# A change to a kernel

A Trainium2 kernel in raw Bass. Each change is traced through the code before it is run; then its result is given, and at the end why.

## The inputs

From the reference program:

~~~python
kernel_name = 'mk_seq_preln_d2_jaxref_r8_26b24a'
~~~

The reference program's inputs, by name, type and shape:

~~~text
L0_attn_x: float32 [2, 1024, 128]
L0_attn_ln_scale: float32 [128]
L0_attn_ln_bias: float32 [128]
L0_attn_Wq: float32 [128, 1024]
L0_attn_Wkv: float32 [128, 512]
L0_attn_qn_scale: float32 [64]
L0_attn_qn_bias: float32 [64]
L0_attn_kn_scale: float32 [64]
L0_attn_kn_bias: float32 [64]
L0_attn_Wout: float32 [1024, 128]
L0_ffn_W1: float32 [8, 128, 512]
L0_ffn_b1: float32 [8, 512]
L0_ffn_W2: float32 [8, 512, 128]
L0_ffn_b2: float32 [8, 128]
L0_ffn_Wr: float32 [128, 8]
L0_ffn_br: float32 [8]
L0_ffn_gamma: float32 [128]
L0_ffn_beta: float32 [128]
L1_attn_key_in: float32 [256, 4, 128]
L1_attn_value_in: float32 [256, 4, 128]
L1_attn_ln_g: float32 [128]
L1_attn_ln_b: float32 [128]
L1_attn_Wu: float32 [256, 128]
L1_attn_bu: float32 [256]
L1_attn_Wv: float32 [256, 128]
L1_attn_bv: float32 [256]
L1_attn_Wb: float32 [128, 128]
L1_attn_bb: float32 [128]
L1_attn_qqw: float32 [128]
L1_attn_qqb: float32 [128]
L1_attn_qkw: float32 [128]
L1_attn_qkb: float32 [128]
L1_attn_lqw: float32 [128]
L1_attn_lqb: float32 [128]
L1_attn_lkw: float32 [128]
L1_attn_lkb: float32 [128]
L1_attn_Wo: float32 [128, 256]
L1_attn_bo: float32 [128]
L1_attn_w_rel: float32 [127]
L1_ffn_w_gate: int32 [384, 128]
L1_ffn_w_up: int32 [384, 128]
L1_ffn_w_down: int32 [128, 384]
~~~

## The kernel

This version passes the check below. Parts that the changes do not touch are left out, as marked.

~~~python
from contextlib import ExitStack
import numpy as np
import concourse.bass as bass
from concourse import mybir
F32 = mybir.dt.float32
F32R = mybir.dt.float32r
I32 = mybir.dt.int32
U32 = mybir.dt.uint32
ALU = mybir.AluOpType
ACT = mybir.ActivationFunctionType
AX_X = mybir.AxisListType.X
P = 128
BATCH, SEQ, DIM = 2, 1024, 128
TILES = SEQ // P
HEADS, GROUPS, DH = 16, 4, 64
# ... lines 16 to 18 left out
EXPERTS, HID, TOP = 8, 512, 2
FT = HID // P
EH, S = 256, 128
# ... lines 22 to 29 left out
QB = 2 * P
WIDE = PAIRS * QB
SLOTS = GROUPS * SEQ // QB
LAG = 5
ADDED = 5
ADDS = ADDED + 1
K_AT, V_AT, Q_AT, U_AT = 0, KV, 2 * KV, 2 * KV + INNER
PROJ = U_AT + INNER
LOG_EXP = 6
T = 4
CW = T * P
CHUNKS = BATCH * TILES // T
PAIRED = [0, 2, 1, 3]
LNS = 4 * CHUNKS
EARLY = TILES // T
# ... lines 45 to 55 left out
def build(nc, a, turn, out):
    with ExitStack() as ctx:
        def sb(name, shape, dt=F32, where=ctx):
            return where.enter_context(nc.sbuf_tensor(name, shape, dt))
        def sem(name):
            return ctx.enter_context(nc.semaphore(name))
        psum = ctx.enter_context(nc.psum_tensor("psum", [P, 4096], F32))
# ... lines 63 to 68 left out
        wr = sb("wr", [P, EXPERTS])
        br = sb("br", [1, EXPERTS])
        lng = sb("lng", [P, 1])
        lnb = sb("lnb", [P, 1])
        uvb_bias = sb("uvb_bias", [P, UVB // P])
        qk_cols = sb("qk_cols", [P, 4])
        ones_square = sb("ones_square", [P, P])
        bo = sb("bo", [P, DIM])
        rel = sb("rel", [P, 3])
        wproj = sb("wproj", [P, PROJ])
        xnt = sb("xnt", [P, BATCH, SEQ])
        ysum = sb("ysum", [P, CHUNKS])
        router = sb("router", [1, BATCH, 8, EXPERTS])
# ... lines 82 to 90 stand in the diff
        second = rest(nc, a, x, ident, wt, psum, sb, sem, out, shared, turn)
        block = ctx.enter_context(nc.Block())
        @block.sync
        def _(sp):
            first[0](sp)
            second[0](sp)
        @block.gpsimd
        def _(pool):
            first[1](pool)
# ... lines 100 to 106 stand in the diff
            second[3](act)
        @block.vector
        def _(dve):
            first[4](dve)
            second[4](dve)
def up_weights(wproj):
    return wproj[:, 0:TOP * HID].rearrange("p (k f) -> p k f", f=HID)
def down_weights(wproj):
    return wproj[:, TOP * HID:2 * TOP * HID].rearrange("p (k t d) -> p k t d", t=FT, d=DIM)
def first_layer(nc, a, xv, x, ident, wt, psum, sb, sem, c):
    with ExitStack() as own:
        def mine(name, shape, dt=F32):
# ... lines 119 to 124 stand in the diff
        wout = mine("wout", [P, HEADS // 2, DIM])
        vecs = mine("vecs", [P, 4, DH])
        cross = mine("cross", [P, 4, DH])
# ... lines 128 to 134 left out
        st = mine("st", [P, BATCH, 3, TILES])
# ... lines 136 to 138 left out
        eps = mine("eps", [P, 1])
        ql = mine("ql", [P, HEADS // 2, SEQ], F32R)
        kh = mine("kh", [P, GROUPS, SEQ], F32R)
# ... lines 142 to 157 stand in the diff
        u_kept_at = [spare(3 + i).rearrange("p (h d) -> p h d", d=DH) for i in range(2)]
        qn = [spare(5 + i) for i in range(2)]
        folding = spare(6).rearrange("p (h d) -> p h d", d=DH)
        xn = [(spare(7), xnt[:, 1, :])[b].rearrange("p (j d) -> p j d", d=DIM) for b in range(BATCH)]
        raw = work[:, 0:W_TILES * P]
        rawi = work[:, W_TILES * P:W_TILES * P + (W_TILES - W_GATE) * P].bitcast(I32)
        diagonal = rinv[:, 0:P]
        x_in = [sem(f"x_in{b}") for b in range(BATCH)]
# ... lines 166 to 184 left out
        xn_made = [sem(f"xn_made{b}") for b in range(BATCH)]
        xn_turned = sem("xn_turned")
# ... lines 187 to 223 left out
        pool_added = sem("pool_added")
        pv_made = sem("pv_made")
# ... lines 226 to 228 left out
        rinv_made = sem("rinv_made")
        fix_made = sem("fix_made")
        ot_made = sem("ot_made")
# ... lines 232 to 237 stand in the diff
        exp0_made = sem("exp0_made")
        exp0_w = sem("exp0_w")
        chosen0_made = sem("chosen0_made")
        wv0_made = sem("wv0_made")
        small = [(c["gamma"][:, :], everywhere(a["L0_ffn_gamma"])), (c["beta"][:, :], everywhere(a["L0_ffn_beta"])),
                 (c["wr"][:, :], a["L0_ffn_Wr"]), (c["br"][:, :], row(a["L0_ffn_br"])),
# ... lines 244 to 253 left out
        def banks(first, n):
            return psum[:, first * 512:(first + n) * 512]
# ... lines 256 to 263 left out
        scores = banks(0, 2)
# ... lines 265 to 267 left out
        LAST = BATCH * SLOTS - 1
        def sums_of(n):
            return banks(5, 1) if n == LAST else sums
        def rows(h):
# ... lines 272 to 274 left out
        def queries(t, m):
            at, g = place(m)
            return t[:, PAIRS * g:PAIRS * (g + 1), at * QB:(at + 1) * QB]
        def sync_part(sp):
            for h in range(2):
                sp.dma_start(x[:, 0, h * T:(h + 1) * T], xv[0][:, h * T:(h + 1) * T]).then_inc(x_in[0], 16)
            sp.dma_start(wproj[:, K_AT:K_AT + KV], a["L0_attn_Wkv"][:, 0:KV]).then_inc(wkv_in, 16)
            sp.dma_start(wproj[:, V_AT:V_AT + KV], a["L0_attn_Wkv"][:, KV:2 * KV]).then_inc(wkv_in, 16)
            sp.dma_start(wproj[:, Q_AT:Q_AT + INNER], a["L0_attn_Wq"]).then_inc(wq_in, 16)
# ... lines 284 to 294 left out
            for b in range(BATCH):
                for m in range(SLOTS):
                    n = SLOTS * b + m
                    at, g = place(m)
                    sp.wait_ge(ql_made, TILES * b + 2 * at + 2)
# ... lines 300 to 314 left out
        def gpsimd_part(pool):
            steps = [0]
            def link(ins):
                steps[0] += 1
                ins.then_inc(pool_step, 1)
                pool.wait_ge(pool_step, steps[0])
# ... lines 321 to 414 left out
        def tensor_part(pe):
# ... lines 416 to 439 left out
            def turn_keys(b, s):
# ... lines 441 to 449 left out
                for g in range(GROUPS):
                    for j in range(2):
                        at = g * QB + j * P
# ... lines 453 to 494 left out
            def unit_scores(n, k):
                b, m = divmod(n, SLOTS)
                at, g = place(m)
# ... lines 498 to 530 left out
            def tile_values(n, kt):
# ... lines 532 to 541 left out
                last.then_inc(pv_made, 1)
            def add_up(n):
# ... lines 544 to 548 left out
                for k, term in enumerate(terms):
                    if k == len(terms) - 1:
                        pe.wait_ge(pool_added, ADDS * (n + 1))
# ... lines 552 to 555 left out
            def project_out(n):
# ... lines 557 to 559 left out
                for t in range(2):
                    for hp in range(PAIRS):
                        for s in range(2):
                            at = hp * QB + t * P + s * DH
# ... lines 564 to 566 left out
            def attention(b, end):
                for ph in range(LAG + 1, end):
# ... lines 569 to 575 left out
                    m, k = divmod(ph, 4)
                    if m < SLOTS:
                        unit_scores(SLOTS * b + m, 2 * k + 1)
                    m, k = divmod(ph - LAG - 1, 4)
                    if 0 <= m < SLOTS:
                        tile_values(SLOTS * b + m, 2 * k)
                        tile_values(SLOTS * b + m, 2 * k + 1)
                    m, k = divmod(ph - LAG - 5, 4)
# ... lines 584 to 589 stand in the diff
                    if ph == 4 * SLOTS:
# ... lines 591 to 598 stand in the diff
                        last.then_inc(logits0_made, 1)
            def early_unit(b, w):
                unit_scores(SLOTS * b + w // 8, w % 8)
# ... lines 602 to 667 left out
            folded(1, 2)
            norms(1, 3)
            turn_queries(1, 1)
# ... lines 671 to 677 stand in the diff
            act.dma_start(aln_s[:, :], column(a["L0_attn_ln_scale"])).then_inc(aln_in, 16)
            act.dma_start(aln_b[:, :], column(a["L0_attn_ln_bias"])).then_inc(aln_in, 16)
            act.add_instruction(mybir.InstLoadActFuncSet(name=nc.get_next_instruction_name(), act_func_set_id=LOG_EXP, ins=[], outs=[]))
            def keep_x(b, first, end):
                act.activation(xnt[:, b, first * P:end * P], banks(0, 2)[:, first * P:end * P], ACT.Identity,
# ... lines 683 to 689 left out
            def keep_values(b, s):
                act.wait_ge(k_projected, 2 * (STEPS * b + s) + 2)
                act.activation(vb[:, :, 2 * s:2 * s + 2, :], kv_at(b, s)[1].rearrange("p (j g d) -> p g j d", j=2, d=DH), ACT.Copy).then_inc(v_made, 1)
# ... lines 693 to 699 left out
            def high_keys(b, s):
                n = STEPS * b + s
                act.wait_ge(k_turned, n + 1)
                act.activation(kh[:, :, s * QB:(s + 1) * QB], k_turn_at.rearrange("p (g q) -> p g q", g=GROUPS), ACT.Copy).then_inc(kh_made, 1)
# ... lines 704 to 709 left out
            def keep_folded(b, j):
# ... lines 711 to 714 left out
                act.activation(u_kept_at[j % 2].rearrange("p h d -> p (h d)"), u_at, ACT.Copy).then_inc(u_kept, 1)
# ... lines 716 to 729 left out
            def keep_w(first, end):
                act.activation(wt[:, first * P:end * P], banks(0, 2), ACT.Copy).then_inc(w_kept, 1)
            def exps(n, kt):
                b, m = divmod(n, SLOTS)
                if m:
                    act.wait_ge(pv_made, TILES * (n - 1) + kt + 1)
                    if kt <= ADDED:
                        act.wait_ge(pool_added, ADDS * (n - 1) + max(kt, 1))
                    else:
                        act.wait_ge(tail_made, 2 * (n - b))
                for h in range(2):
                    act.wait_ge(key_scored, 2 * (TILES * n + kt) + h + 1)
                    act.activation(pt[kt][:, h, :], key_scores[kt % 2][h], ACT.Exp).then_inc(exp_made, 1)
            def keep_out(n):
                act.wait_ge(pv_made, TILES * (n + 1))
                if n:
                    act.wait_ge(y_made, n)
                act.activation(ot, outp, ACT.Copy).then_inc(out_kept, 1)
# ... lines 748 to 764 left out
            def attention(b, end):
                for ph in range(LAG, end):
# ... lines 767 to 774 left out
                    if 0 <= ph - 4 * (SLOTS - 4) < TILES:
                        j = ph - 4 * (SLOTS - 4)
# ... lines 777 to 779 left out
                    m, k = divmod(ph - LAG, 4)
                    if m < SLOTS and ph > LAG:
                        exps(SLOTS * b + m, 2 * k)
                        exps(SLOTS * b + m, 2 * k + 1)
                    if b == 0 and ph == 4 * SLOTS + 1:
# ... lines 785 to 799 stand in the diff
            keep_x(0, 0, T)
            act.wait_ge(xn_turned, 2)
# ... lines 802 to 838 left out
            act.wait_ge(pv_made, TILES * (SLOTS - 1) + 2)
            act.wait_ge(pool_added, ADDS * (SLOTS - 1) + 1)
# ... lines 841 to 874 left out
        def vector_part(dve):
            steps, route = [0], [0]
            def link(ins):
                steps[0] += 1
                ins.then_inc(dve_step, 1)
                dve.wait_ge(dve_step, steps[0])
# ... lines 881 to 907 left out
            def shifts():
# ... lines 909 to 915 left out
                dve.tensor_reduce(q_bias[:, 0:1], diagonal, AX_X, ALU.add).then_inc(shift_made, 1)
            def first_sums():
                dve.wait_ge(scaled_made, 1)
                dve.tensor_reduce(firsts[:, 0, :], folding, AX_X, ALU.add).then_inc(firsts_made, 1)
            def first_columns():
                dve.wait_ge(scaled_made, 2)
                dve.tensor_copy(firsts[:, 1, :], wproj[:, U_AT:U_AT + INNER].rearrange("p (h d) -> p h d", d=DH)[:, :, 0]).then_inc(firsts_made, 1)
# ... lines 923 to 926 left out
            def sum_keys(b, s):
# ... lines 928 to 932 left out
                dve.tensor_reduce(key_sums(b, s)[0], ksq[s % 2].rearrange("p (h d) -> p h d", d=DH), AX_X, ALU.add).then_inc(ksum_made, 1)
            def normal_keys(b, s):
                n = STEPS * b + s
                dve.wait_ge(k_guess, n + 1)
                total, t = key_sums(b, s)
# ... lines 938 to 945 left out
            def low_keys(b, s):
                n = STEPS * b + s
                dve.wait_ge(kh_made, n + 1)
                at = slice(s * QB, (s + 1) * QB)
                dve.tensor_tensor(kl[:, :, at], k_turn_at.rearrange("p (g q) -> p g q", g=GROUPS), kh[:, :, at].bitcast(F32), ALU.subtract)\
                   .then_inc(kl_made, 1)
            def sum_queries(b, j):
# ... lines 953 to 956 left out
                dve.tensor_reduce(q_rate[:, j % 2, 0, :], qsq.rearrange("p (h d) -> p h d", d=DH), AX_X, ALU.add).then_inc(qsum_made, 1)
            def low_queries(b, j):
                n = TILES * b + j
                dve.wait_ge(qh_made, n + 1)
                at = slice(j * P, (j + 1) * P)
                dve.scalar_tensor_tensor(out=ql[:, :, at], in0=q_turn_at.rearrange("p (h q) -> p h q", q=P), scalar=q_bias[:, 0:1],
                                         in1=qh[:, :, at].bitcast(F32), op0=ALU.add, op1=ALU.subtract).then_inc(ql_made, 1)
            def largest(n, k):
# ... lines 965 to 969 left out
                if half:
# ... lines 971 to 975 left out
                    dve.tensor_reduce(nmx[n % 2][:, pair, :], to.rearrange("p f h -> p h f"), AX_X, ALU.min).then_inc(max_made, 1)
            def add_tail(n, h):
                b, m = divmod(n, SLOTS)
                dve.wait_ge(exp_made, 2 * TILES * (n + 1))
                if m:
                    dve.wait_ge(pool_added, ADDS * n)
                dve.tensor_tensor(tail[:, h, :], pt[TILES - 2][:, h, :], pt[TILES - 1][:, h, :], ALU.add).then_inc(tail_made, 1)
            def route_link(ins):
# ... lines 984 to 989 stand in the diff
                dve.wait_ge(logits0_made, 1)
                route_link(dve.scalar_tensor_tensor(out=r[:, 0, :], in0=scores[0:1, 0:EXPERTS], scalar=1.0 / SEQ, in1=c["br"][:, :],
                                                    op0=ALU.mult, op1=ALU.add))
                route_link(dve.tensor_reduce(wv[:, 0, 3:4], r[:, 0, :], AX_X, ALU.max))
                dve.tensor_scalar(r[:, 1, :], r[:, 0, :], wv[:, 0, 3:4], None, ALU.subtract).then_inc(shifted0, 1)
            def choose_experts():
                r = router[:, 0, :, :]
                dve.wait_ge(exp0_made, 1)
                route_link(dve.reciprocal(wv[:, 0, 2:3], wv[:, 0, 2:3]))
                route_link(dve.tensor_scalar(r[:, 3, :], r[:, 2, :], wv[:, 0, 2:3], None, ALU.mult))
                route_link(dve.max(r[:, 4, :], r[:, 3, :]))
                dve.max_index(chosen[:, 0, :], r[:, 4, :], r[:, 3, :]).then_inc(chosen0_made, 1)
                dve.tensor_tensor(r[:, 5, 0:1], r[:, 4, 1:2], r[:, 4, 0:1], ALU.subtract).then_inc(shifted0, 1)
            def weights_of_chosen():
                r = router[:, 0, :, :]
                dve.wait_ge(exp0_w, 1)
                route_link(dve.tensor_scalar(r[:, 6, 1:2], r[:, 6, 0:1], 1.0, None, ALU.add))
                route_link(dve.reciprocal(wv[:, 0, 0:1], r[:, 6, 1:2]))
                dve.tensor_tensor(wv[:, 0, 1:2], wv[:, 0, 0:1], r[:, 6, 0:1], ALU.mult).then_inc(wv0_made, 1)
            def correct(n, step):
# ... lines 1010 to 1012 left out
                else:
                    dve.wait_ge(fix_made, 2 * n + 1)
                    dve.scalar_tensor_tensor(out=sums_of(n), in0=sums_of(n), scalar=2.0, in1=rinv, op0=ALU.subtract, op1=ALU.mult).then_inc(fix_made, 1)
# ... lines 1016 to 1019 left out
            def add(n):
                b, m = divmod(n, SLOTS)
                at = x[:, b, 2 * place(m)[0]:2 * place(m)[0] + 2, :]
# ... lines 1023 to 1025 left out
                dve.tensor_tensor(at, at, sums_of(n)[:, 0:QB].rearrange("p (t d) -> p t d", d=DIM), ALU.subtract).then_inc(x_added, 1)
# ... lines 1027 to 1040 left out
            def attention(b, end):
                for ph in range(LAG + 1, end):
# ... lines 1043 to 1061 left out
                    if 0 <= ph - 4 * 5 < TILES:
                        dve.bn_stats(stats[:, ph - 4 * 5, :], x[:, 1 - b, ph - 4 * 5, :]).then_inc(x_stats, 1)
                    if ph == 4 * 7:
                        dve.wait_ge(x_stats, TILES * (b + 1))
                        aggregate(0, TILES)
                        if b == 0:
# ... lines 1068 to 1079 stand in the diff
            variances(0)
            crosses()
            dve.wait_ge(wkv_in, 32)
# ... lines 1083 to 1114 left out
            dve.wait_ge(pv_made, TILES * (SLOTS - 1) + 3)
            dve.wait_ge(pool_added, ADDS * (SLOTS - 1) + 2)
# ... lines 1117 to 1143 left out
        return sync_part, gpsimd_part, tensor_part, scalar_part, vector_part
def rest(nc, a, x, ident, wt, psum, sb, sem, out, c, turn):
    gamma, beta, bo, ones, br, wr = c["gamma"], c["beta"], c["bo"], c["ones_square"], c["br"], c["wr"]
# ... lines 1147 to 1154 stand in the diff
        minus = mine("minus", [P, CHUNKS, T])
# ... lines 1156 to 1175 stand in the diff
        pool_step = sem("pool_step2")
        var_made = sem("var2_made")
        inv_made = sem("inv_made")
        rows_made = sem("rows_made")
        rows_turned = sem("rows_turned")
        rows_kept = sem("rows_kept")
        logits_made = sem("logits_made")
        shifted = sem("shifted")
# ... lines 1184 to 1194 stand in the diff
        gelu_made = sem("gelu_made")
        beta_added = c["beta_added"]
        ffn_made = sem("ffn_made")
# ... lines 1198 to 1217 left out
        UP = TOP * FT
        IN = UVB // P
        ROWS_1 = CHUNKS - EARLY
        ROWS_2 = ROWS_1 + CHUNKS
        def batch_half(ch):
            return ch // 2, ch % 2
# ... lines 1224 to 1228 left out
        def turned(ch):
            return c["xnt"][:, 0, ch * CW:(ch + 1) * CW] if ch < EARLY else turned1[:, ch - EARLY, :]
        def wide(m):
            return psum[:, (m % 4) * CW:(m % 4 + 1) * CW]
        def by_token(m):
            return psum[:, (4 + m % 2) * CW:(5 + m % 2) * CW]
        def aside(b):
            return other(0) if b else by_token(0)
# ... lines 1237 to 1239 left out
        def other(m):
            return psum[:, (6 + m % 2) * CW:(7 + m % 2) * CW]
# ... lines 1242 to 1244 left out
        def wait_wide(pe, m):
# ... lines 1246 to 1248 left out
            if m < FIRST_IN:
                pe.wait_ge(gelu_made, m + 1)
# ... lines 1251 to 1256 left out
        def wait_by_token(pe, m):
            if m >= 2:
                pe.wait_ge(token_out, m - 1)
        OTHER = ([("rows", n) for n in range(ROWS_2)]
                 + [("turned_q", 0), ("dots", 0), ("turned_q", 1), ("dots", 1)]
                 + [("rows", n) for n in range(ROWS_2, ROWS_2 + CHUNKS)])
        def wait_other(pe, m):
# ... lines 1264 to 1266 left out
            if kind == "rows":
                pe.wait_ge(rows_kept, n + 1)
# ... lines 1269 to 1272 left out
        def sync_part(sp):
            sp.wait_ge(chosen_made, 1)
            es = [sp.value_load(chosen[0:1, 1, k:k + 1], min_val=0, max_val=EXPERTS - 1) for k in range(TOP)]
            for k, e in enumerate(es):
                sp.dma_start(w1s[1][:, k, :], a["L0_ffn_W1"][bass.ds(e, 1), :, :].rearrange("e d f -> d (e f)")).then_inc(up_in[1], 16)
            for k, e in enumerate(es):
                sp.dma_start(b1s[:, 1, k, :], a["L0_ffn_b1"][bass.ds(e, 1), :].rearrange("e (t f) -> f (e t)", f=P), allow_slow_non_contiguous=True).then_inc(b1_in[1], 16)
            for k, e in enumerate(es):
                sp.dma_start(w2s[1][:, k, :, :], a["L0_ffn_W2"][bass.ds(e, 1), :, :].rearrange("e (t f) d -> f (e t) d", f=P)).then_inc(down_in[1], 16)
                sp.dma_start(b2s[:, 1, k, :], a["L0_ffn_b2"][bass.ds(e, 1), :]).then_inc(down_in[1], 16)
# ... lines 1283 to 1287 left out
            sp.wait_ge(stored, 16 * CHUNKS)
        def gpsimd_part(pool):
# ... lines 1290 to 1299 left out
            def shortcut(ch):
                b, h = batch_half(ch)
                k = 2 * CHUNKS + ch
                pool.wait_ge(rows_made, ROWS_1 + ch + 1)
# ... lines 1304 to 1313 left out
                pool.tensor_tensor(xb[:, ch, :, :], xb[:, ch, :, :], yb[:, :, :], ALU.add).then_inc(short_made, 1)
# ... lines 1315 to 1318 left out
            pool.wait_ge(shifted, 1)
            pool.tensor_tensor(router[:, 1, 2, :], base_e[:, :], router[:, 1, 1, :], ALU.pow).then_inc(exp_made, 1)
            pool.wait_ge(shifted, 2)
            pool.tensor_tensor(router[:, 1, 6, 0:1], base_e[:, 0:1], router[:, 1, 5, 0:1], ALU.pow).then_inc(exp_w, 1)
            pool.wait_ge(rows_made, ROWS_1)
            for ch in range(EARLY, CHUNKS):
                pool.tensor_tensor(xb[:, ch, :, :], xc(ch), over_mid(beta[:, :], T), ALU.add).then_inc(beta_added, 1)
            for ch in range(CHUNKS):
                root(CHUNKS + ch)
                root(2 * CHUNKS + ch, 1)
                root(2 * CHUNKS + ch, 0, False)
                shortcut(ch)
            root(3 * CHUNKS)
# ... lines 1332 to 1338 stand in the diff
                others[0] += 1
                return other(others[0] - 1)
            def turn(n, ch):
                pe.wait_ge(rows_made, n + 1)
                at = next_other()
                for t in range(T):
# ... lines 1345 to 1369 stand in the diff
                    m = FIRST_IN + n * IN + e
                    wait_wide(pe, m)
                    pe.matmul(wide(m), wt[:, e * P:(e + 1) * P], turned(ch), start=True, stop=True).then_inc(uvb_made, 1)
            def turn_position(h):
                pe.wait_ge(heads_made, h + 1)
                pe.wait_ge(turn_in, 16)
                pe.matmul(next_other(), turn_q[:, :], heads[:, 1, 0, :], start=True, stop=True).then_inc(turned_q, 1)
            def gau_dots(h):
                at = next_other()
# ... lines 1379 to 1395 left out
            def gate_up(n):
                pe.wait_ge(rows_kept, ROWS_2 + n + 1)
# ... lines 1398 to 1403 left out
            def down(n):
# ... lines 1405 to 1409 left out
                for t in range(T):
                    for k in range(HT):
                        last = pe.matmul(by_token(n)[:, t * P:(t + 1) * P], hid1[n % 2][:, k, t * P:(t + 1) * P],
# ... lines 1413 to 1448 stand in the diff
            ffn_down(3)
            gau_in(0, 0)
            turn(ROWS_1 + 2, 2)
            gau_in(1, 1)
            gau_in(2, 2)
            turn(ROWS_1 + 3, 3)
# ... lines 1455 to 1477 left out
        def scalar_part(act):
            def keep(n, ch, scale=None, bias=None, total=None):
                act.wait_ge(rows_turned, n + 1)
                at = other(OTHER.index(("rows", n)))
                if scale is None:
# ... lines 1483 to 1488 stand in the diff
                    m = ch * UP + n
                    act.wait_ge(hid_made, m + 1)
                    if n == 0:
                        act.wait_ge(b1_in[b], 16 * TOP)
                        if ch >= 2:
                            act.wait_ge(ffn_made, ch - 1)
                    act.activation(hid[ch % 2][:, n, :], wide(m), ACT.Gelu, bias=b1s[:, b, n // FT, n % FT:n % FT + 1]).then_inc(gelu_made, 1)
# ... lines 1496 to 1500 left out
            def gau_heads(h):
# ... lines 1502 to 1504 left out
                for l, n in ((1, 0), (0, 1), (0, 0), (1, 1)):
                    last = act.activation(heads[:, l, n, :], uvb[:, 2 * l + h, IN - 1, :], ACT.Identity, bias=c["qk_cols"][:, 2 + n:3 + n],
                                          scale=c["qk_cols"][:, n:n + 1])
                last.then_inc(heads_made, 1)
            def gates(n):
                for k in range(HT):
                    act.wait_ge(pair_made, n * HT + k + 1)
                    if n >= 2:
# ... lines 1513 to 1522 stand in the diff
            keep(ROWS_1 + 1, 1, c["lng"][:, 0:1], c["lnb"][:, 0:1])
            silu(0, 0)
            keep(ROWS_1 + 2, 2, c["lng"][:, 0:1], c["lnb"][:, 0:1])
            silu(1, 1)
            silu(2, 2)
            keep(ROWS_1 + 3, 3, c["lng"][:, 0:1], c["lnb"][:, 0:1])
# ... lines 1529 to 1539 left out
        def vector_part(dve):
            steps = [0]
            def link(ins):
                steps[0] += 1
                ins.then_inc(step, 1)
                dve.wait_ge(step, steps[0])
            def moments(k, rows, eps, outer=0.0):
# ... lines 1547 to 1551 left out
                link(last)
# ... lines 1553 to 1555 left out
                last.then_inc(var_made, 1)
            def normalise(k, rows, ch, which=0):
                dve.wait_ge(inv_made, k + 1 - EARLY if k < CHUNKS else k + CHUNKS + 1 - EARLY)
# ... lines 1559 to 1573 stand in the diff
                link(dve.tensor_scalar(r[:, 3, :], r[:, 2, :], wv[:, b, 2:3], None, ALU.mult))
# ... lines 1575 to 1591 stand in the diff
                dve.scalar_tensor_tensor(out=b2w[:, b, 1, :], in0=b2s[:, b, 1, :], scalar=wv[:, b, 1:2], in1=b2w[:, b, 0, :],
                                         op0=ALU.mult, op1=ALU.add).then_inc(w2_scaled, 1)
            def after_ffn(ch, first=lambda: None, second=lambda: None):
                k = CHUNKS + ch
                y = rows_of(ch)
                dve.wait_ge(ffn_made, ch + 1)
                dve.tensor_tensor(y, by_token(ch).rearrange("p (t d) -> p t d", d=DIM), y, ALU.add).then_inc(token_out, 1)
                dve.wait_ge(token_out, ch + 1)
                moments(k, y, LN_EPS)
                for t in range(T):
                    last = dve.scalar_tensor_tensor(out=y[:, t, :], in0=y[:, t, :], scalar=mv[:, k, t, 0:1], in1=gamma[:, :],
                                                    op0=ALU.subtract, op1=ALU.mult)
                link(last)
                first()
                dve.wait_ge(inv_made, 3 * ch + ROWS_1 + 1)
                dve.wait_ge(beta_added, ch + 1)
                for t in range(T):
                    last = dve.scalar_tensor_tensor(out=xc(ch)[:, t, :], in0=y[:, t, :], scalar=inv[:, k, 0, t:t + 1], in1=xb[:, ch, t, :],
                                                    op0=ALU.mult, op1=ALU.add)
                last.then_inc(new_x, 1)
                dve.wait_ge(new_x, ch + 1)
                k = 2 * CHUNKS + ch
                moments(k, xc(ch), LN_EPS, LN_EPS)
                second()
                dve.wait_ge(inv_made, 3 * ch + ROWS_1 + 2)
                for t in range(T):
                    last = dve.tensor_scalar(y[:, t, :], xc(ch)[:, t, :], mv[:, k, t, 0:1], inv[:, k, 1, t:t + 1], ALU.subtract, ALU.mult)
                last.then_inc(rows_made, 1)
            def gau_same(h):
# ... lines 1621 to 1623 left out
                dve.tensor_tensor(prod[:, 0, :], heads[:, 0, 0, :], heads[:, 0, 1, :], ALU.mult).then_inc(prod_made, 1)
                dve.tensor_tensor(prod[:, 2, :], heads[:, 1, 0, :], heads[:, 1, 1, :], ALU.mult).then_inc(prod_made, 1)
            def gau_cross(h):
                dve.wait_ge(turned_q, h + 1)
                dve.tensor_tensor(prod[:, 1, :], other(OTHER.index(("turned_q", h))), heads[:, 0, 1, :], ALU.mult).then_inc(prod_made, 1)
            def products(h, n):
                l, m = ((0, 0), (1, 0), (1, 1))[n]
                dve.wait_ge(silu_made, (2 * l + h + 1) * IN)
                dve.tensor_tensor(vu[:, h, n, :, :], uvb[:, 2 * m + h, 2:4, :], uvb[:, 2 * l + h, 0:2, :], ALU.mult).then_inc(vu_made[h], 1)
# ... lines 1633 to 1675 left out
            def add_bias(ch):
                dve.wait_ge(b2_spread, ch // 2 + 1)
                if ch >= EARLY:
                    dve.wait_ge(rows_turned, ch - EARLY + 1)
                y = rows_of(ch)
                dve.tensor_tensor(y, y, over_mid(aside(ch // 2)[:, 2 * P:3 * P], T), ALU.add).then_inc(b2_added, 1)
            for ch in (2, 3):
# ... lines 1683 to 1696 stand in the diff
            products(0, 2)
            gau_same(0)
# ... lines 1699 to 1725 left out
def turn_of_position_1():
# ... lines 1727 to 1730 left out
    at = np.arange(half)
# ... lines 1732 to 1735 left out
def kernel(**inputs):
# ... lines 1737 to 1745 left out
    turn = nc.dram_tensor("turn", (S, S), F32, kind="ExternalInput").ap()
# ... lines 1747 to 1751 left out
~~~

## The check

Each version is built for the chip and then run in the instruction-level simulator with its race detector on. The run must end, and the outputs must be finite and agree with the reference within bounds. A version can fail by a data race, a semaphore race, a deadlock, NaN or inf, wrong values, a read of memory that it has not written, or a refusal by the build. The simulator fills memory that was never written with NaN and refuses most reads of bytes that still belong to an earlier tile. The race detector takes semaphore waits and drains, with what follows from them, as order. Queue order serves between TensorE's matmuls and transposes, except in the row-tile case below; on another engine it does not order a compute instruction's write after an earlier compute instruction's read, whatever the distance. It also counts as data races, when nothing orders them, two engines on one PSUM bank and 32-partition quadrant, reads included; two matmuls from different row tiles of one tiling mode into one bank and quadrant; and two Pool instructions in which different Q7 cores both read or both write the same 16 partitions, the cores being counted from each operand's start partition. A wait on an engine's compute instruction covers its earlier compute instructions. Most reads of SBUF or PSUM bytes last written under another tensor's name are refused, padding included.

## Change 1, to the kernel above

~~~diff
--- before.py
+++ after.py
@@ -82,9 +82,14 @@
         chosen = sb("chosen", [1, BATCH, EXPERTS], U32)
         wv = sb("wv", [1, BATCH, 4])
         b1s = sb("b1s", [P, BATCH, TOP, FT])
+        wb = sb("wb", [P, BATCH, TOP])
+        row_high = [sb("row_high0", [P, SEQ], F32R)]
+        row_low = [sb("row_low0", [P, SEQ], F32R)]
         b2s = sb("b2s", [1, BATCH, TOP, DIM])
         shared = dict(gamma=gamma, beta=beta, wr=wr, br=br, lng=lng, lnb=lnb, uvb_bias=uvb_bias, qk_cols=qk_cols,
                       ones_square=ones_square, bo=bo, rel=rel, wproj=wproj, xnt=xnt, ysum=ysum, router=router, chosen=chosen, wv=wv,
+                      row_high=row_high, row_low=row_low, up_high=[], up_low=[],
+                      wb=wb, wb_spread=sem("wb_spread"), w2_scaled=sem("w2_scaled"), up_high_made=sem("up_high_made"), up_low_made=sem("up_low_made"),
                       b1s=b1s, b2s=b2s, beta_added=sem("beta_added"), b1_in=[sem(f"b1_in{b}") for b in range(BATCH)],
                       up_in=[sem(f"up_in{b}") for b in range(BATCH)], down_in=[sem(f"down_in{b}") for b in range(BATCH)])
         first = first_layer(nc, a, xv, x, ident, wt, psum, sb, sem, shared)
@@ -100,7 +105,7 @@
             second[1](pool)
         @block.tensor
         def _(pe):
-            second[2](pe, first[2](pe))
+            second[2](pe, *first[2](pe))
         @block.scalar
         def _(act):
             first[3](act)
@@ -119,6 +124,7 @@
             return sb(name, shape, dt, own)
         wproj, xnt, ysum = c["wproj"], c["xnt"], c["ysum"]
         router, chosen, wv = c["router"], c["chosen"], c["wv"]
+        space = mine("space", [P, 12 * SEQ])
         qh = mine("qh", [P, HEADS // 2, SEQ], F32R)
         kl = mine("kl", [P, GROUPS, SEQ], F32R)
         wmean = mine("wmean", [P, NORMED])
@@ -142,16 +148,15 @@
         vb = mine("vb", [P, GROUPS, TILES, DH])
         part = mine("part", [P, 2, 2, 2])
         nmx = [mine(f"nmx{i}", [P, 4, 2]) for i in range(2)]
-        space = mine("space", [P, 12 * SEQ])
         UW = 2 * WIDE
-        pt = [space[:, k * UW:(k + 1) * UW].rearrange("p (h q) -> p h q", h=2) for k in range(TILES)]
-        work = space[:, TILES * UW:]
-        acc = [work[:, i * UW:(i + 1) * UW].rearrange("p (h q) -> p h q", h=2) for i in range(2)]
-        tail = work[:, 2 * UW:3 * UW].rearrange("p (h q) -> p h q", h=2)
+        work = space[:, 0:4 * UW]
+        acc = [work[:, 2 * i * UW:(2 * i + 1) * UW].rearrange("p (h q) -> p h q", h=2) for i in range(2)]
+        tail = work[:, UW:2 * UW].rearrange("p (h q) -> p h q", h=2)
         ot = work[:, 3 * UW:3 * UW + WIDE]
         rinv = work[:, 3 * UW + WIDE:4 * UW]
         def spare(k):
-            return space[:, k * UW:(k + 1) * UW]
+            return space[:, (4 + k) * UW:(5 + k) * UW]
+        pt = [spare(k).rearrange("p (h q) -> p h q", h=2) for k in range(TILES)]
         ksq = [spare(0)[:, i * 2 * KV:(i + 1) * 2 * KV] for i in range(2)]
         kn = [spare(1 + i).rearrange("p (h t d) -> p h t d", t=2, d=DH) for i in range(2)]
         qsq = spare(7)
@@ -232,6 +237,8 @@
         y_made = sem("y_made")
         x_added = sem("x_added")
         rows0_kept = sem("rows0_kept")
+        rows0_summed = sem("rows0_summed")
+        rows0_low = sem("rows0_low")
         logits0_made = sem("logits0_made")
         route_step = sem("route_step")
         shifted0 = sem("shifted0")
@@ -584,6 +591,8 @@
                     if 0 <= m < SLOTS and k == 0 and SLOTS * b + m < LAST:
                         add_up(SLOTS * b + m)
                     if b and ph == 4 * SLOTS + LAG:
+                        pe.wait_ge(wv0_made, 1)
+                        pe.matmul(banks(4, 1)[:, P:P + TOP], c["ones_square"][0:1, :], wv[:, 0, 0:TOP], start=True, stop=True).then_inc(c["wb_spread"], 1)
                         add_up(LAST)
                     if 0 <= m < SLOTS and k == 3 and SLOTS * b + m < LAST:
                         project_out(SLOTS * b + m)
@@ -591,8 +600,9 @@
                         pe.wait_ge(part_made, 8 * SLOTS * (b + 1))
                         pe.wait_ge(xn_made[1], TILES * (b + 1))
                         turn_x(1, 0, TILES)
-                    if b and ph == 4 * SLOTS + 2:
-                        pe.wait_ge(rows0_kept, 2)
+                    if b and ph == 4 * SLOTS + 1:
+                        pe.wait_ge(rows0_summed, 1)
+                        pe.wait_ge(rows0_low, 1)
                         pe.wait_ge(shared_in, 16 * len(small))
                         for h in range(2):
                             last = pe.matmul(scores[0:1, 0:EXPERTS], ysum[:, h:h + 1], c["wr"][:, :], start=(h == 0), stop=(h == 1))
@@ -671,7 +681,7 @@
             folded(1, 3)
             produce(1)
             attention(1, 4 * SLOTS + LAG + 5)
-            return project_out
+            return project_out, rows0_low
         def scalar_part(act):
             for k, name in enumerate(("qn_scale", "qn_bias", "kn_scale", "kn_bias")):
                 act.dma_start(vecs[:, k, :], everywhere(a[f"L0_attn_{name}"])).then_inc(vec_in, 16)
@@ -785,15 +795,18 @@
                         act.wait_ge(xn_turned, 3)
                         keep_x(1, 0, TILES)
                     if b and ph == 4 * SLOTS + 1:
-                        act.wait_ge(xn_turned, 4)
+                        act.wait_ge(rows0_summed, 1)
                         for h in range(2):
-                            act.activation(xnt[:, 0, h * CW:(h + 1) * CW], scores[:, h * CW:(h + 1) * CW], ACT.Copy, accum_out=ysum[:, h:h + 1]).then_inc(rows0_kept, 1)
-                    if b and ph == 4 * SLOTS + 3:
+                            act.activation(c["row_high"][0][:, h * CW:(h + 1) * CW], scores[:, h * CW:(h + 1) * CW], ACT.Copy).then_inc(rows0_kept, 1)
+                    if b and ph == 4 * SLOTS + 2:
                         act.wait_ge(shifted0, 1)
                         act.activation(router[:, 0, 2, :], router[:, 0, 1, :], ACT.Exp, accum_out=wv[:, 0, 2:3]).then_inc(exp0_made, 1)
-                    if b and ph == 4 * SLOTS + 4:
+                    if b and ph == 4 * SLOTS + 3:
                         act.wait_ge(shifted0, 2)
                         act.activation(router[:, 0, 6, 0:1], router[:, 0, 5, 0:1], ACT.Exp).then_inc(exp0_w, 1)
+                    if b and ph == 4 * SLOTS + 5:
+                        act.wait_ge(c["up_in"][0], 16 * TOP)
+                        act.activation(c["up_high"][0][:, :], wproj[:, 0:TOP * HID], ACT.Copy).then_inc(c["up_high_made"], 1)
             act.wait_ge(marks_made, 3)
             act.wait_ge(aln_in, 32)
             act.wait_ge(xn_turned, 1)
@@ -984,6 +997,25 @@
                 route[0] += 1
                 ins.then_inc(route_step, 1)
                 dve.wait_ge(route_step, route[0])
+            def weigh_first():
+                wb, b2s, b2w = c["wb"], c["b2s"], c["b2w"]
+                dve.wait_ge(c["wb_spread"], 1)
+                dve.wait_ge(pv_made, TILES * LAST + 1)
+                dve.wait_ge(pool_added, ADDS * LAST + 1)
+                route_link(dve.tensor_copy(wb[:, 0, :], banks(4, 1)[:, P:P + TOP]))
+                dve.wait_ge(c["down_in"][0], 16 * 2 * TOP)
+                for k in range(TOP):
+                    dve.tensor_scalar(down_weights(wproj)[:, k, :, :], down_weights(wproj)[:, k, :, :], wb[:, 0, k:k + 1], None, ALU.mult)
+                route_link(dve.tensor_scalar(b2w[:, 0, 0, :], b2s[:, 0, 0, :], wv[:, 0, 0:1], None, ALU.mult))
+                dve.scalar_tensor_tensor(out=b2w[:, 0, 1, :], in0=b2s[:, 0, 1, :], scalar=wv[:, 0, 1:2], in1=b2w[:, 0, 0, :],
+                                         op0=ALU.mult, op1=ALU.add).then_inc(c["w2_scaled"], 1)
+            def sum_rows():
+                dve.wait_ge(xn_turned, 4)
+                dve.tensor_reduce(ysum[:, 0:2], scores.rearrange("p (h k) -> p h k", h=2), AX_X, ALU.add).then_inc(rows0_summed, 1)
+            def low_rows(h):
+                at = slice(h * CW, (h + 1) * CW)
+                dve.wait_ge(rows0_kept, h + 1)
+                dve.tensor_tensor(c["row_low"][0][:, at], scores[:, at], c["row_high"][0][:, at].bitcast(F32), ALU.subtract).then_inc(rows0_low, 1)
             def best_experts():
                 r = router[:, 0, :, :]
                 dve.wait_ge(shared_in, 16 * len(small))
@@ -1068,12 +1100,20 @@
                             variances(1)
                         else:
                             dve.tensor_scalar(st[:, 0, 0, :], mv[:, :, 1], LN_EPS, None, ALU.add).then_inc(var_made, 1)
-                    if b and ph == 4 * SLOTS + 3:
+                    if b and ph == 4 * SLOTS + 1:
+                        sum_rows()
+                        for h in range(2):
+                            low_rows(h)
+                    if b and ph == 4 * SLOTS + 2:
                         best_experts()
+                        choose_experts()
                     if b and ph == 4 * SLOTS + 4:
-                        choose_experts()
+                        weights_of_chosen()
                     if b and ph == 4 * SLOTS + 5:
-                        weights_of_chosen()
+                        dve.wait_ge(c["up_high_made"], 1)
+                        dve.tensor_tensor(c["up_low"][0][:, :], wproj[:, 0:TOP * HID], c["up_high"][0][:, :].bitcast(F32), ALU.subtract)\
+                           .then_inc(c["up_low_made"], 1)
+                        weigh_first()
             for h in range(2):
                 dve.wait_ge(x_in[0], 16 * 2)
                 moments(0, h * T, (h + 1) * T)
@@ -1147,8 +1187,20 @@
     with ExitStack() as own:
         def mine(name, shape, dt=F32):
             return sb(name, shape, dt, own)
+        row_high, row_low, up_high, up_low = c["row_high"], c["row_low"], c["up_high"], c["up_low"]
+        up_high_made, up_low_made = c["up_high_made"], c["up_low_made"]
+        up_high.append(mine("up_high0", [P, TOP * HID], F32R))
+        up_low.append(mine("up_low0", [P, TOP * HID], F32R))
+        heads = mine("heads", [P, BATCH, 2, CW])
+        c["b2w"] = b2w = mine("b2w", [1, BATCH, 2, DIM])
+        vu = mine("vu", [P, BATCH, 3, 2, CW])
+        prod = mine("prod", [P, 3, CW])
         hid = [mine(f"hid{i}", [P, TOP * FT, CW]) for i in range(2)]
         xb = mine("xb", [P, CHUNKS, T, DIM])
+        row_high.append(mine("row_high1", [P, SEQ], F32R))
+        row_low.append(mine("row_low1", [P, SEQ], F32R))
+        up_high.append(mine("up_high1", [P, TOP * HID], F32R))
+        up_low.append(mine("up_low1", [P, TOP * HID], F32R))
         stats = mine("stats", [P, LNS, T, 6])
         mv = mine("mv", [P, LNS, T, 2])
         inv = mine("inv", [P, LNS, 2, T])
@@ -1156,20 +1208,16 @@
         half_power = mine("half_power", [P, 2 * T])
         base_e = mine("base_e", [1, EXPERTS])
         y1 = mine("y1", [P, CHUNKS - EARLY, T, DIM])
-        yb = mine("yb", [P, T, DIM])
-        turned1 = mine("turned_rows", [P, CHUNKS - EARLY, CW])
+        yb = c["wproj"][:, 2 * TOP * HID:].rearrange("p (t d) -> p t d", d=DIM)
         ysum, router, chosen, wv = c["ysum"], c["router"], c["chosen"], c["wv"]
         turn_q = mine("turn_q", [P, S])
-        wb = mine("wb", [P, BATCH, TOP])
+        wb = c["wb"]
         w1s = [up_weights(c["wproj"]), mine("w1s", [P, TOP, HID])]
+        turned1 = w1s[1].rearrange("p (n a) f -> p n (a f)", n=CHUNKS - EARLY)
         w2s = [down_weights(c["wproj"]), mine("w2s", [P, TOP, FT, DIM])]
         b1s, b2s = c["b1s"], c["b2s"]
-        b2w = mine("b2w", [1, BATCH, 2, DIM])
         uvb = mine("uvb", [P, CHUNKS, UVB // P, CW])
-        heads = mine("heads", [P, BATCH, 2, CW])
-        prod = mine("prod", [P, 3, CW])
         kern = mine("kern", [P, BATCH, 2, 3, T])
-        vu = mine("vu", [P, BATCH, 3, 2, CW])
         gate = [hid[i][:, 0:HT, :] for i in range(2)]
         hid1 = [hid[i][:, HT:2 * HT, :] for i in range(2)]
         step = sem("step")
@@ -1184,11 +1232,13 @@
         exp_made = sem("exp2_made")
         chosen_made = sem("chosen_made")
         wv_made = sem("wv_made")
-        wb_spread = sem("wb_spread")
+        rows1_summed = sem("rows1_summed")
+        rows1_low = sem("rows1_low")
+        wb_spread = c["wb_spread"]
         exp_w = sem("exp_w")
         up_in, down_in = c["up_in"], c["down_in"]
         b1_in = c["b1_in"]
-        w2_scaled = sem("w2_scaled")
+        w2_scaled = c["w2_scaled"]
         b2_spread = sem("b2_spread")
         b2_added = sem("b2_added")
         hid_made = sem("hid_made")
@@ -1332,7 +1382,7 @@
             root(3 * CHUNKS + 1)
             root(3 * CHUNKS + 2)
             root(3 * CHUNKS + 3)
-        def tensor_part(pe, project_out):
+        def tensor_part(pe, project_out, rows0_low):
             others = [0]
             def next_other():
                 wait_other(pe, others[0])
@@ -1345,25 +1395,32 @@
                     last = pe.transpose(at[:, t * P:(t + 1) * P], rows_of(ch)[:, t, :], ident[:, :])
                 last.then_inc(rows_turned, 1)
             def ffn_up(ch, first=0, end=UP):
-                b = ch // 2
-                if ch % 2 == 0 and first == 0:
-                    pe.wait_ge(up_in[b], 16 * TOP)
+                b, h = batch_half(ch)
+                rows = slice(h * CW, (h + 1) * CW)
+                if first == 0:
+                    pe.wait_ge(up_low_made, b + 1)
+                    if b:
+                        pe.wait_ge(rows1_low, h + 1)
                 for n in range(first, end):
                     m = ch * UP + n
                     wait_wide(pe, m)
-                    pe.matmul(wide(m), w1s[b][:, n // FT, (n % FT) * P:(n % FT + 1) * P], turned(ch),
-                              start=True, stop=True).then_inc(hid_made, 1)
-            def ffn_down(ch):
+                    w = slice(n * P, (n + 1) * P)
+                    pe.matmul(wide(m), up_low[b][:, w], row_high[b][:, rows], start=True, stop=False)
+                    pe.matmul(wide(m), up_high[b][:, w], row_high[b][:, rows], start=False, stop=False)
+                    pe.matmul(wide(m), up_high[b][:, w], row_low[b][:, rows], start=False, stop=True).then_inc(hid_made, 1)
+            def ffn_down(ch, first=0, end=T):
                 b = ch // 2
-                pe.wait_ge(gelu_made, (ch + 1) * UP)
-                pe.wait_ge(w2_scaled, b + 1)
-                wait_by_token(pe, ch)
-                for t in range(T):
+                if first == 0:
+                    pe.wait_ge(gelu_made, (ch + 1) * UP)
+                    pe.wait_ge(w2_scaled, b + 1)
+                    wait_by_token(pe, ch)
+                for t in range(first, end):
                     o = by_token(ch)[:, t * P:(t + 1) * P]
                     for n in range(UP):
                         last = pe.matmul(o, hid[ch % 2][:, n, t * P:(t + 1) * P], w2s[b][:, n // FT, n % FT, :],
                                          start=(n == 0), stop=(n == UP - 1))
-                last.then_inc(ffn_made, 1)
+                if end == T:
+                    last.then_inc(ffn_made, 1)
             def gau_in(n, ch):
                 pe.wait_ge(rows_kept, ROWS_1 + n + 1)
                 for e in range(IN):
@@ -1413,36 +1470,42 @@
                                          wt[:, (W_DOWN + k) * P:(W_DOWN + k + 1) * P], start=(k == 0), stop=(k == HT - 1))
                 last.then_inc(down_made, 1)
             def logits():
-                pe.wait_ge(rows_kept, ROWS_1)
+                pe.wait_ge(rows1_summed, 2)
                 for h in range(2):
-                    last = pe.matmul(aside(1)[0:1, 0:EXPERTS], ysum[:, 2 + h:3 + h], wr[:, :], start=(h == 0), stop=(h == 1))
+                    last = pe.matmul(by_token(1)[0:1, 0:EXPERTS], ysum[:, 2 + h:3 + h], wr[:, :], start=(h == 0), stop=(h == 1))
                 last.then_inc(logits_made, 1)
-            def spread(b):
-                if b:
-                    pe.wait_ge(wv_made, 1)
-                pe.matmul(aside(b)[:, P:P + TOP], ones[0:1, :], wv[:, b, 0:TOP], start=True, stop=True).then_inc(wb_spread, 1)
+            def spread():
+                pe.wait_ge(wv_made, 1)
+                pe.matmul(aside(1)[:, P:P + TOP], ones[0:1, :], wv[:, 1, 0:TOP], start=True, stop=True).then_inc(wb_spread, 1)
             def spread_bias(b):
                 pe.wait_ge(w2_scaled, b + 1)
                 pe.matmul(aside(b)[:, 2 * P:3 * P], ones[0:1, :], b2w[:, b, 1, :], start=True, stop=True).then_inc(b2_spread, 1)
-            ffn_up(0, 0, 3)
+            pe.wait_ge(rows0_low, 2)
+            ffn_up(0, 0, 4)
             project_out(BATCH * SLOTS - 1)
-            ffn_up(0, 3, UP)
-            spread(0)
-            ffn_up(1, 0, 2)
+            spread_bias(0)
+            ffn_up(0, 4, UP)
+            ffn_up(1, 0, 4)
             turn(0, 2)
             turn(1, 3)
-            ffn_up(1, 2, 4)
+            pe.wait_ge(b2_added, 2)
+            ffn_down(0, 0, 1)
             logits()
-            spread_bias(0)
             ffn_up(1, 4, UP)
-            pe.wait_ge(b2_added, 2)
-            ffn_down(0)
-            spread(1)
-            ffn_down(1)
+            ffn_down(0, 1, T)
+            pe.wait_ge(rows_kept, ROWS_1)
+            pe.wait_ge(rows1_low, 2)
+            spread()
+            pe.wait_ge(shifted, 1)
+            ffn_down(1, 0, 2)
+            ffn_up(2, 0, 4)
+            ffn_down(1, 2, T)
+            ffn_up(2, 4, UP)
             spread_bias(1)
-            ffn_up(2)
-            ffn_up(3)
-            ffn_down(2)
+            ffn_up(3, 0, 4)
+            ffn_down(2, 0, 2)
+            ffn_up(3, 4, UP)
+            ffn_down(2, 2, T)
             pe.wait_ge(b2_added, CHUNKS)
             turn(ROWS_1, 0)
             turn(ROWS_1 + 1, 1)
@@ -1483,6 +1546,9 @@
                     act.activation(turned(ch), at, ACT.Copy, **({} if total is None else dict(accum_out=total))).then_inc(rows_kept, 1)
                 else:
                     act.activation(turned(ch), at, ACT.Identity, bias=bias, scale=scale).then_inc(rows_kept, 1)
+            def keep_high(h):
+                act.wait_ge(rows1_summed, h + 1)
+                act.activation(row_high[1][:, h * CW:(h + 1) * CW], other(h), ACT.Copy).then_inc(rows_kept, 1)
             def gelu(ch, first=0, end=UP):
                 b = ch // 2
                 for n in range(first, end):
@@ -1513,10 +1579,11 @@
                         act.wait_ge(up_taken, (n - 2) * HT + k + 1)
                     act.activation(gate[n % 2][:, k, :], wide(FIRST_PAIR + 2 * (n * HT + k)), ACT.Silu).then_inc(gate_made, 1)
             gelu(0)
-            gelu(1, 0, 2)
-            keep(0, 2, total=ysum[:, 2:3])
-            keep(1, 3, total=ysum[:, 3:4])
-            gelu(1, 2, UP)
+            gelu(1)
+            keep_high(0)
+            keep_high(1)
+            act.wait_ge(up_in[1], 16 * TOP)
+            act.activation(up_high[1][:, :], w1s[1].rearrange("p k f -> p (k f)"), ACT.Copy).then_inc(up_high_made, 1)
             for ch in range(2, CHUNKS):
                 gelu(ch)
             keep(ROWS_1, 0, c["lng"][:, 0:1], c["lnb"][:, 0:1])
@@ -1559,15 +1626,21 @@
                 for t in range(T):
                     last = dve.tensor_scalar(rows_of(ch)[:, t, :], rows[:, t, :], mv[:, k, t, 0:1], inv[:, k, which, t:t + 1], ALU.subtract, ALU.mult)
                 last.then_inc(rows_made, 1)
+            def sum_rows(h):
+                dve.wait_ge(rows_turned, h + 1)
+                dve.tensor_reduce(ysum[:, 2 + h:3 + h], other(h), AX_X, ALU.add).then_inc(rows1_summed, 1)
+            def low_rows(h):
+                at = slice(h * CW, (h + 1) * CW)
+                dve.wait_ge(rows_kept, h + 1)
+                dve.tensor_tensor(row_low[1][:, at], other(h), row_high[1][:, at].bitcast(F32), ALU.subtract).then_inc(rows1_low, 1)
             def route():
                 b = 1
                 r = router[:, b, :, :]
                 dve.wait_ge(logits_made, 1)
-                link(dve.scalar_tensor_tensor(out=r[:, 0, :], in0=aside(b)[0:1, 0:EXPERTS], scalar=1.0 / SEQ, in1=br[:, :],
+                link(dve.scalar_tensor_tensor(out=r[:, 0, :], in0=by_token(1)[0:1, 0:EXPERTS], scalar=1.0 / SEQ, in1=br[:, :],
                                               op0=ALU.mult, op1=ALU.add))
                 link(dve.tensor_reduce(wv[:, b, 3:4], r[:, 0, :], AX_X, ALU.max))
                 dve.tensor_scalar(r[:, 1, :], r[:, 0, :], wv[:, b, 3:4], None, ALU.subtract).then_inc(shifted, 1)
-                add_bias(0)
                 dve.wait_ge(exp_made, 1)
                 link(dve.tensor_reduce(wv[:, b, 2:3], r[:, 2, :], AX_X, ALU.add))
                 link(dve.reciprocal(wv[:, b, 2:3], wv[:, b, 2:3]))
@@ -1575,17 +1648,16 @@
                 link(dve.max(r[:, 4, :], r[:, 3, :]))
                 dve.max_index(chosen[:, b, :], r[:, 4, :], r[:, 3, :]).then_inc(chosen_made, 1)
                 dve.tensor_tensor(r[:, 5, 0:1], r[:, 4, 1:2], r[:, 4, 0:1], ALU.subtract).then_inc(shifted, 1)
-                add_bias(1)
                 dve.wait_ge(exp_w, 1)
                 link(dve.tensor_scalar(r[:, 6, 1:2], r[:, 6, 0:1], 1.0, None, ALU.add))
                 link(dve.reciprocal(wv[:, b, 0:1], r[:, 6, 1:2]))
                 dve.tensor_tensor(wv[:, b, 1:2], wv[:, b, 0:1], r[:, 6, 0:1], ALU.mult).then_inc(wv_made, 1)
-            def weigh(b):
-                dve.wait_ge(wb_spread, b + 1)
+            def weigh():
+                b = 1
+                dve.wait_ge(wb_spread, 2)
                 link(dve.tensor_copy(wb[:, b, :], aside(b)[:, P:P + TOP]))
                 dve.wait_ge(down_in[b], 16 * 2 * TOP)
-                if b:
-                    dve.wait_ge(wv_made, 1)
+                dve.wait_ge(wv_made, 1)
                 for k in range(TOP):
                     dve.tensor_scalar(w2s[b][:, k, :, :], w2s[b][:, k, :, :], wb[:, b, k:k + 1], None, ALU.mult)
                 link(dve.tensor_scalar(b2w[:, b, 0, :], b2s[:, b, 0, :], wv[:, b, 0:1], None, ALU.mult))
@@ -1683,14 +1755,21 @@
                 moments(ch, xc(ch), LN_EPS)
             for ch in (2, 3):
                 normalise(ch, xc(ch), ch)
-            weigh(0)
+            for ch in (0, 1):
+                add_bias(ch)
+            for h in range(2):
+                sum_rows(h)
             route()
-            weigh(1)
+            for h in range(2):
+                low_rows(h)
+            dve.wait_ge(up_high_made, 2)
+            dve.tensor_tensor(up_low[1][:, :], w1s[1].rearrange("p k f -> p (k f)"), up_high[1][:, :].bitcast(F32), ALU.subtract).then_inc(up_low_made, 1)
+            weigh()
             after_ffn(0)
+            after_ffn(1)
             for ch in (2, 3):
                 add_bias(ch)
             dve.wait_ge(b2_added, CHUNKS)
-            after_ffn(1)
             after_ffn(2)
             after_ffn(CHUNKS - 1, lambda: products(0, 0), lambda: products(1, 0))
             products(0, 1)
~~~

### Trace

1. Hunks in order.
- Shared: `wb`, `row_high0`, `row_low0` (F32R, 1024 floats each), empty lists `up_high`/`up_low`, and four semaphores moved into `shared`.
- `tensor_part` now returns `project_out, rows0_low`.
- `space` is allocated first; `work` is its first 4 UW and `pt`/`spare` are the last 8.
- PE attention: the wb matmul to bank 4 at ph 69, and logits at ph 65 instead of 66.
- ACT attention: `row_high` copies at 65, exps at 66 and 67, `up_high0` at 69.
- DVE: `sum_rows`, `low_rows`, `weigh_first`; the routing moves earlier.
- `rest`: new allocation order, `yb` in `wproj`, `turned1` in `w1s[1]`.
- `ffn_up` becomes three F32R products, `ffn_down` is split, `logits` goes to bank 5, and the PE, ACT and DVE schedules are reordered.

2. Names. `first_layer` uses `c["up_high"][0]` and `c["b2w"]` only inside callbacks. Those run in the Block after `rest(...)` has appended and set them. The tuple is unpacked by `*first[2](pe)` into `tensor_part(pe, project_out, rows0_low)`. Closed.

3. Overlay of the two layers. PAIRS = 16/4/2 = 2, WIDE = 512, UW = 1024, and `space` is 12288 floats.
- acc[0] is 0..1024, tail 1024..2048, acc[1] 2048..3072, ot/rinv 3072..4096, pt[k] from 4096+1024k.
- In `rest`, up_high0 lies on acc[0], up_low0 on tail, heads on acc[1]+ot+rinv, b2w (512) on the first half of pt[0], vu (6144) up to 10752, prod (1536) up to 12288 exactly.
- hid then covers `qh` (8192). xb, row_high1 and row_low1 cover `kl` (2048+1024+1024). up_high1 and up_low1 start at `wmean`.

4. Does up_low0 overwrite a tail still being read for n=31? `exps` waits `tail_made, 2 * (n - b)`. At n=15 that is 30, tails 0 to 14. At n=17 it is 32, so one of n=0..15 makes no tail. Since n=1 to 15 count every earlier one, the skipped slot is m=15, and n=31 makes none through `add_tail`. The last tail is n=30, and Pool's sixth add of n=30 reads it. PE `add_up(30)` waits `pool_added, ADDS * 31` and runs at ph 66 (ph-10 = 56, m=14, k=0).

5. Does up_high0 (ACT, ph 69) overwrite acc[0] while `add_up(30)` reads it? The `pv_made` waits of exps(31, .) reach only PE ph 65. `project_out(30)` is at ph 69 (m=14, k=3) and needs the corrected sums of n=30, which need `rinv`. `correct` is a Newton step around an approximate `rinv`, with the log/exp table set loaded, so the approximation plausibly comes from ACT after the sums. The ACT lines for ph 66 to 69 are left out. The order is consistent with the dependences but not printed.

6. b2w on pt[0]. `weigh_first` waits `pv_made, TILES * LAST + 1` (249) and `pool_added, ADDS * LAST + 1` (187). Those are the PE read of pt[0] and Pool's first add of n=31. Closed by these two lines.

7. Bank 4 at ph 69. `tile_values(31,6)` and `(31,7)` precede (ph-6 = 63), and the values depend on the last exponentials. The exponentials have therefore read the key scores before the matmul writes `banks(4, 1)[:, P:P+TOP]`. `add_up(LAST)` uses bank 5, a separate bank, while DVE copies bank 4. The next bank 4 write is `spread_bias(0)`, which waits `w2_scaled` 1, after the copy.

8. Cycle in ph 65 to 69? At 65: DVE sums, `rows0_summed`, ACT copies half 0 then 1, DVE low 0, `rows0_low` 1, PE logits. PE's `project_out(29)` (ph 65, m=13, k=3) stands before the logits. ACT's exps(31,0..1) need pv_made up to 242, from PE ph 62. At 66: DVE best waits logits, ACT exp waits `shifted0` 1, DVE chooses. At 67 ACT waits `shifted0` 2; at 68 DVE gives `wv0_made`; at 69 PE waits it. No cycle in printed lines.

9. Banks 0 and 1 in ph 65. ACT waits `rows0_summed`; DVE's low 0 waits `rows0_kept` 1, so DVE reads bank 0 while ACT may read bank 1. Logits write bank 0 after `rows0_low` 1, which follows both reads. `ffn_up(0,0,4)` writes banks 0..3 after `rows0_low` 2, and the DVE read of the logits lies before `wv0_made`. Closed.

10. Operands. `up_high`, `up_low`, `row_high`, `row_low` are all F32R tiles written by ACT or DVE as F32R, and the subtractions read `.bitcast(F32)`. Each matmul pairs F32R with F32R, N=512, one bank, start on the first and stop on the third. The dropped low×low term is tiny. DVE takes one PSUM input in `low_rows`. `by_token(1)[0:1, 0:EXPERTS]` is a single PSUM input.

11. PE sequence in `rest`.
- spread_bias(0) → DVE add_bias 0, 1 → `b2_added` 2 → ffn_down(0,0,1) in bank 4.
- turn(0,2), turn(1,3) in banks 6, 7 → sum_rows → logits in bank 5. PE has seen `rows_made`, which follows the DVE add of n=31 that read bank 5.
- ffn_up(1,4..) needs only gelu. ACT then runs keep_high (rows_kept 1, 2); DVE leaves route through Pool's exps and runs low_rows; PE's `rows1_low` 2 is met.
- spread() writes bank 6 after both reads of it. ffn_down(1) writes bank 5 after `shifted` 1, which follows the DVE read of the logits.

12. Later trips. ffn_up(2) waits `up_low_made` 2, fed by DVE after ACT's `up_high_made` 2, which follows `up_in[1]`, fed by sync after `chosen_made`; nothing there waits for PE ffn_up(2). gelu(2) waits ffn_made 1, done. gelu(3) waits ffn_made 2, done by ffn_down(1,2,T). ffn_down(2,0,2) waits gelu_made 24, w2_scaled 2, token_out 1 (after_ffn(0)). after_ffn(1) needs ffn_made 2, before add_bias 2, 3. PE's `b2_added` 4 follows. ffn_down(3) waits token_out 2. No cycle.

13. `turned1` on `w1s[1]`: 2×512 against TOP×HID = 1024 floats, so shapes agree. ACT writes it in keep(ROWS_1+2), after a PE turn that follows `up_low_made` 2, thus after both reads. `yb` is wproj 2048..2560, 512 floats = T·DIM, clear of w2s[0] (1024..2048).

14. `wmean` to `wout`: NORMED is left out; what `rest` places from `wmean` on may fall on `wout`, read by project_out(31). DVE reaches `rest` after its first part, whose add of n=31 consumes that projection. up_high1 comes later still. Where Pool's constants fall depends on NORMED too.

15. Space: the shared part grows by 8 KiB. The first layer's private part only reorders. The total needs W_TILES, NORMED and the tensors left out, so it cannot be formed.

16. Semaphores: `wb_spread` is PE only, `w2_scaled` DVE only, `up_high_made` ACT only, `rows_kept` ACT only. Each producer is in order on one engine.

17. Weighing: no printed line fails. The riskiest access is ACT's write of up_high0 over acc[0] at ph 69, whose closing wait is most likely the one on the sums of n=30 in the unprinted lines. b2w over pt[0] is closed by the `pv_made` and `pool_added` waits. The forecast is a pass, with a data race there, or space, as the residual risk.

Verdict before the run: it passes the check (chance of passing: 73 in 100).

### Result

The version passed the check. It also gave the right result on a Trainium2 chip.

## Why change 1 passed

A near version failed with a data race:

~~~text
PsumBankConflict: PSUM bank conflict (core 0): Activation READ(psum) and the earlier DVE READ(psum) both use PSUM bank 0, partitions 0-31, and nothing orders them: the earlier instruction is DVE instruction #723 and engine Activation is only synchronized with DVE instructions through #717.
Prior Instruction I-10463 : DVE TensorReduce wait:S[xn_turned]>=4 out=[dt.float32@ysum_set:[[4, 128], [1, 2]]] in=[dt.float32@psum_set:[[4096, 128], [512, 2], [1, 512]]] op=AluOpType.add axis=AxisListType.X  update:S[rows0_summed]++1
[cut]
~~~

From that version to this one:

~~~diff
--- before.py
+++ after.py
@@ -796,5 +796,5 @@
                         keep_x(1, 0, TILES)
                     if b and ph == 4 * SLOTS + 1:
-                        act.wait_ge(xn_turned, 4)
+                        act.wait_ge(rows0_summed, 1)
                         for h in range(2):
                             act.activation(c["row_high"][0][:, h * CW:(h + 1) * CW], scores[:, h * CW:(h + 1) * CW], ACT.Copy).then_inc(rows0_kept, 1)
@@ -1548,5 +1548,5 @@
                     act.activation(turned(ch), at, ACT.Identity, bias=bias, scale=scale).then_inc(rows_kept, 1)
             def keep_high(h):
-                act.wait_ge(rows_turned, h + 1)
+                act.wait_ge(rows1_summed, h + 1)
                 act.activation(row_high[1][:, h * CW:(h + 1) * CW], other(h), ACT.Copy).then_inc(rows_kept, 1)
             def gelu(ch, first=0, end=UP):
~~~

The easiest place to break is bank 0 at `ph == 4 * SLOTS + 1`, where three reads follow PE's transposes. DVE `sum_rows` waits `xn_turned, 4` and reduces `scores` (banks 0 and 1). ACT copies the same banks into `row_high`, and DVE `low_rows` subtracts from them. `act.wait_ge(rows0_summed, 1)` starts ACT only after the reduce. `low_rows(h)` waits `rows0_kept, h + 1`, so its first pass reads bank 0 only after ACT's copy of bank 0 has completed.

The near version had `act.wait_ge(xn_turned, 4)` there. Both readers then started on the same PE event. The message names exactly that: Activation READ and the DVE TensorReduce that updates `rows0_summed`, bank 0, partitions 0-31, nothing ordering them.

The deciding rule is the task's checker rule that reads count on one bank and quadrant. The Trainium skill's PSUM page supports it for the chip: ScalarE-read with VectorE-read collided in every measured execute.

`keep_high` has the same shape: `rows1_summed, h + 1` puts ACT's read of `other(h)` behind `sum_rows(h)`. The message does not name that pair.

The trace in hindsight. The forecast was right. Step 9 decided it with "ACT waits `rows0_summed`".

Step 1 is false at "four semaphores moved into `shared`": `wb_spread` and `w2_scaled` move there, while `up_high_made` and `up_low_made` are new. Step 4 leaves out half of its count: the wait at n=17 comes after the slots n=0..16, whose tails would give 34, and it asks for 32, so one of them is missing. That the missing one is slot 15 is an inference, since the calls of `add_tail` are left out. Steps 9 and 11 say "both reads": banks 0 and 6 each have three, the sum, the ACT copy and the subtraction.

Step 11 also passes over `rows1_summed`, the second line changed. Step 5, the missing tail of n=31 in step 4, and NORMED in step 14 rest on left-out lines or a guess. The pass settles the step 5 race and the space doubt of step 15 for the checker.

To carry over. When a change adds a second engine's read of a PSUM bank and quadrant, check that one of the two readers waits for the other's completion and not only for the matmul or transpose that filled the bank, in each place where the pattern is repeated.
